# A change to a kernel

A Trainium2 kernel in raw Bass. Each change is traced through the code before it is run; then its result is given, and at the end why.

## The inputs

The reference program's inputs, by name, type and shape:

~~~text
x: float32 [4, 256, 256]
ctx_2048: float32 [4, 1601, 256]
mask_BxSx4224_bf0: bool [4, 256, 528]
L0_xattn_wq: float32 [256, 256]
L0_xattn_wk: float32 [256, 256]
L0_xattn_wv: float32 [256, 256]
L0_xattn_wo: float32 [256, 256]
L0_ffn_gate_w: float32 [32, 256]
L0_ffn_Wg: float32 [32, 256, 96]
L0_ffn_Wu: float32 [32, 256, 96]
L0_ffn_Wd: float32 [32, 96, 256]
L0_ffn_cWg: float32 [16, 256, 128]
L0_ffn_cWu: float32 [16, 256, 128]
L0_ffn_cWd: float32 [16, 128, 256]
L1_xattn_Wq: float32 [256, 2048]
L1_xattn_Wk: float32 [256, 512]
L1_xattn_Wv: float32 [256, 512]
L1_xattn_Wo: float32 [2048, 256]
L1_xattn_q_norm_w: float32 [128]
L1_xattn_k_norm_w: float32 [128]
L1_ffn_w_gate: float32 [1024, 256]
L1_ffn_w_up: float32 [1024, 256]
L1_ffn_w_down: float32 [256, 1024]
L1_ffn_ln_weight: float32 [1024]
~~~

## The kernel

This version passes the check below. Parts that the changes do not touch are left out, as marked.

~~~python
from contextlib import ExitStack
import concourse.bass as bass
from concourse import mybir
ALU = mybir.AluOpType
ACT = mybir.ActivationFunctionType
AX = mybir.AxisListType
F32 = mybir.dt.float32
F32R = mybir.dt.float32r
BF16 = mybir.dt.bfloat16
U32 = mybir.dt.uint32
P = 128
BANK = 512
HI, LO = 0, 1
# ... lines 14 to 16 left out
    def __init__(self, sem, per_round, before=0):
        self.sem, self.per_round, self.before = sem, per_round, before
    def level(self, rnd, k):
        return rnd * self.per_round + (self.before + k)
# ... lines 21 to 23 left out
    def sb(self, name, shape, dt=F32):
        return self.ctx.enter_context(self.nc.sbuf_tensor(f"{self.tag}_{name}", shape, dt))
    def ps(self, name, shape, dt=F32):
        return self.ctx.enter_context(self.nc.psum_tensor(f"{self.tag}_{name}", shape, dt))
    def sem(self, name):
        return self.ctx.enter_context(self.nc.semaphore(f"{self.tag}_{name}"))
    def counted(self, name, per_round, before=0):
        return Signal(self.sem(name), per_round, before)
def f32(ap):
    return ap.bitcast(F32)
def cached_attention(nc, x_sb, eye, half_power, x, kv_cache, wq, wk, wv, wo):
    B, S, D = x.shape
    KV = kv_cache.shape[1]
    DC = D // P
# ... lines 38 to 40 left out
    KT = FULL + 1
    COLS = KV + S
    COLS_EVEN = COLS + COLS % 2
    TILES = KT + QT
    NB = -(-COLS // BANK)
    SCALE = float(D) ** -0.5
    assert DC == 2 and QT == 2 and FULL == 12 and NB == 4
    with ExitStack() as ctx:
        r = Room(nc, ctx, "ca")
        sb, ps, sem, counted = r.sb, r.ps, r.sem, r.counted
# ... lines 51 to 67 left out
        bias = sb("bias", [P, QT])
# ... lines 69 to 73 left out
        ps_t = ps("ps_t", [P, 2, BANK])
        ps_m = ps("ps_m", [P, 2, BANK])
        def to_blocks(bank, n, m=P):
# ... lines 77 to 86 left out
        Q, K, V, M_PROBS = 0, 1, 2, 3
# ... lines 88 to 123 left out
        y_ready = counted("y_ready", 1)
        added = counted("added", QT, before=1)
# ... lines 126 to 131 left out
        def _(sp):
# ... lines 133 to 143 left out
            with sp.Fori(0, B - 1) as b:
                row = kv_cache[bass.ds(b + 1, 1), :, :]
# ... lines 146 to 166 left out
        def _(act):
# ... lines 168 to 177 left out
            def body(b, last):
                def move(m):
                    move_hi(ready.level(b, m + 1), *moves[m])
                def exp(t, k):
# ... lines 182 to 184 left out
                    nc.scalar.activation(probs[:, t, a:z], ps_s[:, :, :].rearrange("p n m -> p (n m)")[:, a:z],
                                         ACT.Exp, bias=bias[:, t:t + 1], scale=SCALE,
                                         accum_out=half_sum[:, t, k:k + 1]).then_inc(exped.sem, 1)
# ... lines 188 to 204 left out
        def _(dve):
# ... lines 206 to 214 left out
            def norm(b):
                for t in range(QT):
                    nc.vector.bn_stats(stats[:, t, :], x_sb[:, bass.ds(b * QT + t, 1), :]
                                       .rearrange("p a d -> p (a d)")).then_inc(stat.sem, 1)
                dve.wait_ge(stat.sem, stat.level(b, 2))
                nc.vector.memset(fence[:, :], 0.0)
                for t in range(QT):
                    nc.vector.bn_aggr(mean_var[:, t, :], stats[:, t, :]).then_inc(stat.sem, 1)
                dve.wait_ge(stat.sem, stat.level(b, 4))
                nc.vector.tensor_scalar(var_eps[:, :], mean_var[:, :, 1], LN_EPS, None, ALU.add
                                        ).then_inc(var_ready.sem, 1)
                dve.wait_ge(rstd_ready.sem, rstd_ready.level(b, 1))
                for t in range(QT):
                    nc.vector.tensor_scalar(xn[:, t, :], x_sb[:, bass.ds(b * QT + t, 1), :]
                                            .rearrange("p a d -> p (a d)"), mean_var[:, t, 0:1],
                                            rstd[:, t:t + 1], ALU.subtract, ALU.mult).then_inc(xn_ready.sem, 1)
# ... lines 231 to 233 left out
            def body(b, last):
# ... lines 235 to 270 left out
                for t in range(QT):
                    row = x_sb[:, bass.ds(b * QT + t, 1), :].rearrange("p a d -> p (a d)")
# ... lines 273 to 276 left out
        def _(pe):
# ... lines 278 to 289 left out
            def turn(m, b):
                if m == 0:
                    pe.wait_ge(xn_ready.sem, xn_ready.level(b, 2))
                    for c in range(DC):
                        for t in range(QT):
                            mm = nc.tensor.transpose(ps_t[:, 0, (c * QT + t) * P:(c * QT + t + 1) * P],
                                                     xn[:, t, c * P:(c + 1) * P], eye[:, :])
                elif m < TURNS - 1:
                    if m == 1:
                        pe.wait_ge(cache_in.sem, cache_in.level(b, 32))
                    c, g = (m - 1) // 3, (m - 1) % 3
                    for k in range(4):
                        mm = nc.tensor.transpose(ps_t[:, m % 2, k * P:(k + 1) * P],
                                                 cache[:, 4 * g + k, c * P:(c + 1) * P], eye[:, :])
                else:
                    for c in range(DC):
                        mm = nc.tensor.transpose(ps_t[:, 1, c * (REST + 1):c * (REST + 1) + REST],
                                                 cache[0:REST, FULL, c * P:(c + 1) * P], eye[0:REST, 0:REST])
                mm.then_inc(ready.sem, 1)
# ... lines 309 to 382 left out
def experts(nc, x_sb, eye, half_power, gate_w, wg, wu, wd, cwg, cwu, cwd):
    TT, D = x_sb.shape[1], x_sb.shape[2]
    T = TT * P
    E = gate_w.shape[0]
    I = wg.shape[2]
    CI = cwg.shape[2]
    ROUNDS = cwg.shape[0]
    U = 3
    HALVES = T // BANK
    DC = D // P
    TOP = 4
# ... lines 394 to 398 left out
    with ExitStack() as ctx:
        r = Room(nc, ctx, "ex")
        sb, ps, sem, counted = r.sb, r.ps, r.sem, r.counted
# ... lines 402 to 406 left out
        gate = sb("gate", [E, D])
# ... lines 408 to 425 left out
        silu = sb("silu", [P, HALVES, BANK])
        act_gu = sb("act_gu", [P, HALVES, BANK])
        aT = [sb(f"aT{u}", [P, 2, T], F32R) for u in range(U)]
        ps_g = ps("ps_g", [P, HALVES, BANK])
        ps_u = ps("ps_u", [P, HALVES, BANK])
        ps_y = ps("ps_y", [P, banks_y, BANK])
# ... lines 432 to 438 left out
        turned = sem("turned")
# ... lines 440 to 449 left out
        gate_ready = counted("gate_ready", U * HALVES)
        up_ready = counted("up_ready", U * HALVES)
        silu_ready = counted("silu_ready", U * HALVES)
# ... lines 453 to 456 left out
        y_ready = counted("y_ready", U * banks_y)
        added = counted("added", U * TT)
# ... lines 459 to 468 left out
        def turn(i, u):
            return ((u - 1) % U, i + 1 if u > 0 else i)
# ... lines 471 to 552 left out
        def _(dve):
            for t in range(TT):
                nc.vector.bn_stats(stats[:, t, :], x_sb[:, t, :]).then_inc(stat, 1)
# ... lines 556 to 559 left out
            nc.vector.tensor_scalar(var_eps[:, :], mean_var[:, :, 1], LN_EPS, None, ALU.add).then_inc(var_ready, 1)
            dve.wait_ge(rstd_ready, 1)
            for t in range(TT):
                nc.vector.tensor_scalar(xn[:, t, :], x_sb[:, t, :], mean_var[:, t, 0:1], rstd[:, t:t + 1],
                                        ALU.subtract, ALU.mult).then_inc(xn_ready, 1)
# ... lines 565 to 572 left out
            step = [0]
            def then(ins):
                step[0] += 1
                ins.then_inc(route, 1)
                dve.wait_ge(route, step[0])
# ... lines 578 to 600 left out
            def add(i, u):
                for t in range(TT):
                    dve.wait_ge(y_ready.sem, y_ready.level(i, u * banks_y + t // 2 + 1))
                    if t == 0:
                        dve.wait_ge(cw_ready.sem, cw_ready.level(i, u + 1))
                    nc.vector.scalar_tensor_tensor(x_sb[:, t, :], ps_y[:, t // 2, (t % 2) * D:(t % 2 + 1) * D],
                                                   cw_unit[u][:, t:t + 1], x_sb[:, t, :], ALU.mult, ALU.add
                                                   ).then_inc(added.sem, 1)
            def body(i, first, last):
                for u in range(U):
# ... lines 611 to 614 left out
                    for h in range(HALVES):
                        if not (first and u == 0):
                            dve.wait_ge(a_lo.sem, a_lo.level(i, (u - 1) * HALVES + h + 1))
                        dve.wait_ge(silu_ready.sem, silu_ready.level(i, u * HALVES + h + 1))
                        dve.wait_ge(up_ready.sem, up_ready.level(i, u * HALVES + h + 1))
# ... lines 620 to 628 left out
        def _(pe):
# ... lines 630 to 634 left out
            for c in range(DC):
                for h in range(HALVES):
# ... lines 637 to 640 left out
                    mm.then_inc(turned, 1)
# ... lines 642 to 645 left out
            mm.then_inc(turned, 1)
# ... lines 647 to 653 left out
            def gate_up(i, u, first):
                n = width[u]
                pe.wait_ge(w_lo[u].sem, w_lo[u].level(i, 1))
                for h in range(HALVES):
                    if not first:
                        pe.wait_ge(a_ready.sem, a_ready.level(i, (u - 1) * HALVES + h + 1))
                    for m, (bank, done) in enumerate(((ps_g, gate_ready), (ps_u, up_ready))):
                        for c in range(DC):
                            mm = product(bank[0:n, h, :], lambda s: w[u][:, s, (m * DC + c) * n:(m * DC + c + 1) * n],
                                         lambda s: hT[:, s, c, h * BANK:(h + 1) * BANK], c == 0, c == DC - 1)
                        mm.then_inc(done.sem, 1)
            def down(i, u, first):
                n = width[u]
                for t in range(TT):
                    if t % 4 == 0:
                        pe.wait_ge(a_lo.sem, a_lo.level(i, u * HALVES + t // 4 + 1))
                    if not first and t % 2 == 0:
                        pe.wait_ge(added.sem, added.level(i, (u - 1) * TT + t + 2))
                    mm = product(ps_y[:, t // 2, (t % 2) * D:(t % 2 + 1) * D],
                                 lambda s: aT[u][0:n, s, t * P:(t + 1) * P],
                                 lambda s: w[u][0:n, s, 2 * DC * n:2 * DC * n + D], True, True)
                    if t % 2 == 1:
                        mm.then_inc(y_ready.sem, 1)
# ... lines 677 to 685 left out
def grouped_attention(nc, x_sb, eye, half_power, encoder, wq, wk, wv, wo, q_norm_w, k_norm_w):
    TT, D = x_sb.shape[1], x_sb.shape[2]
    B, KV, _ = encoder.shape
# ... lines 689 to 691 left out
    G = wk.shape[1] // DH
    HG = wq.shape[1] // (G * DH)
    DC = D // P
    FULL = KV // P
    REST = KV - FULL * P
    KT = FULL + 1
    COLS_EVEN = KV + KV % 2
    NB = -(-KV // BANK)
    RMS_EPS = 1e-6
    STEPS = HG * QT
    KVJ = (KT + 1) // 2
    ENCJ = 6 + DC
    TB = 3
# ... lines 705 to 709 left out
    JOBS = len(key_tiles)
    RING = ("xT", "encT", "q", "kv", "qT", "kT", "pT", "y")
    ROW = [("encT", m, G) for m in (0, 3, 1, 4, 2, 5, 6, 7)]
    def step_plan(n, last):
        g, s = n // STEPS, n % STEPS
        turn = [("pT", (n - 1) * JOBS + k, 0) for k in range(JOBS)] if 1 <= n <= STEPS * G else []
# ... lines 716 to 761 left out
    with ExitStack() as ctx:
        r = Room(nc, ctx, "ga")
        sb, ps, sem, counted = r.sb, r.ps, r.sem, r.counted
# ... lines 765 to 801 left out
        ps_t = ps("ps_t", [P, TB, BANK])
# ... lines 803 to 841 left out
        class Rows:
# ... lines 843 to 846 left out
            def bank(self, e):
# ... lines 848 to 854 left out
            def before(self, e):
                return empty.sem, empty.level(self.b, self.at[e][0] - TB + 1)
        class Start(Rows):
            def __init__(self):
                self.b, self.last, self.at = 0, False, pro_at
            def bank(self, e):
# ... lines 861 to 867 left out
            def before(self, e):
# ... lines 869 to 878 left out
        def ring_parts(e, bank, p):
# ... lines 880 to 895 left out
            step, k = m // JOBS, m % JOBS
# ... lines 897 to 901 left out
        def _(sp):
# ... lines 903 to 905 left out
            def load_encoder(b):
                row = encoder[bass.ds(b, 1), :, :]
# ... lines 908 to 948 left out
        def _(pool):
# ... lines 950 to 959 left out
            def small(e, b, n):
# ... lines 961 to 965 left out
                if kind == "q_eps":
# ... lines 967 to 971 left out
                    nc.gpsimd.tensor_tensor(heads, heads, q_scale[:, :].unsqueeze(2)
                                            .broadcast_to([P, QT * HG, DH]), ALU.mult).then_inc(q_normed.sem, 1)
                if kind == "k_eps":
# ... lines 975 to 979 left out
                    nc.gpsimd.tensor_tensor(kn[:, a:z, :], kn[:, a:z, :], k_scale[:, a:z].unsqueeze(2)
                                            .broadcast_to([P, z - a, DH]), ALU.mult).then_inc(k_normed.sem, 1)
# ... lines 982 to 1005 left out
        def _(act):
            def split_in(n, k):
# ... lines 1008 to 1012 left out
                nc.scalar.activation(w_in[:, HI, a:z], w_in_raw[:, a:z], ACT.Copy).then_inc(w_in_hi.sem, 1)
            def ring(rows_, e, p):
# ... lines 1015 to 1018 left out
                bank = rows_.bank(e)
                if kind == "q":
                    for h in range(HG):
                        last_one = nc.scalar.activation(qn[:, m, h * DH:(h + 1) * DH],
                                                        ps_t[:, bank, h * DH:(h + 1) * DH], ACT.Square,
                                                        accum_out=q_sq[:, m * HG + h:m * HG + h + 1])
                elif kind == "kv":
                    tiles, top = kv_tiles(m)
                    src = ps_t[0:top, bank, 0:len(tiles) * 2 * DH].rearrange("p (t m d) -> p t m d", m=2, d=DH)
                    for i, tile in enumerate(tiles):
                        nc.scalar.activation(kn[0:top, tile, :], src[:, i, 0, :], ACT.Square,
                                             accum_out=k_sq[0:top, tile:tile + 1])
                    last_one = nc.scalar.activation(v[p][0:top, HI, tiles[0]:tiles[-1] + 1, :], src[:, :, 1, :],
                                                    ACT.Copy)
                else:
                    src, dst = ring_parts(e, bank, p)
                    scale = qk_w[:, 0:1] if kind == "kT" else 1.0
# ... lines 1036 to 1045 left out
            def body(b, last):
                row = Rows(b, last)
                def exp(n, k):
# ... lines 1049 to 1051 left out
                    nc.scalar.activation(probs[n % 2][:, a:z],
                                         ps_s[:, :, :].rearrange("p n m -> p (n m)")[:, a:z], ACT.Exp,
                                         bias=neg_max[:, n % 2:n % 2 + 1],
                                         accum_out=half_sum[:, n % 2, k:k + 1]).then_inc(exped.sem, 1)
                for n in range(N_STEPS + DRAIN):
# ... lines 1057 to 1076 left out
                    if with_out:
                        act.wait_ge(out_here.sem, out_here.level(b, u + 1))
                        if g and u % HG == 0:
                            act.wait_ge(*row.full(("y", g - 1, 0)))
                        nc.scalar.activation(oT[:, HI, u % HG, :], out_n[:, :], ACT.Copy).then_inc(out_hi.sem, 1)
                    if s in SPLIT_AT and g < G and not (last and g >= G - 2):
                        split_in(b * G + g + 2, SPLIT_AT.index(s))
                    if s == 5 and g < G:
                        if g:
                            act.wait_ge(*row.full(("y", g - 1, 0)))
                        act.wait_ge(w_out_in.sem, w_out_in.level(b * G + g, 16))
                        nc.scalar.activation(w_out[:, HI, :], w_out_raw[:, :], ACT.Copy).then_inc(w_out_hi.sem, 1)
            rows(act, body)
        @block.vector
        def _(dve):
            dve.wait_ge(norm_in, 32)
            nc.vector.tensor_tensor(qk_w[:, :], norm_w[:, 0:1], norm_w[:, 1:2], ALU.mult).then_inc(qk_ready, 1)
            dve.wait_ge(cleared, 5)
            def norm(b):
                for t in range(QT):
                    nc.vector.bn_stats(stats[:, t, :], x_sb[:, bass.ds(b * QT + t, 1), :]
                                       .rearrange("p a d -> p (a d)")).then_inc(stat.sem, 1)
                dve.wait_ge(stat.sem, stat.level(b, QT))
                nc.vector.memset(fence[:, :], 0.0)
                for t in range(QT):
                    nc.vector.bn_aggr(mean_var[:, t, :], stats[:, t, :]).then_inc(stat.sem, 1)
                dve.wait_ge(stat.sem, stat.level(b, 2 * QT))
                nc.vector.tensor_scalar(var_eps[:, :], mean_var[:, :, 1], LN_EPS, None, ALU.add
                                        ).then_inc(var_ready.sem, 1)
                dve.wait_ge(rstd_ready.sem, rstd_ready.level(b, 1))
                for t in range(QT):
                    last_one = nc.vector.tensor_scalar(xn[:, t, :], x_sb[:, bass.ds(b * QT + t, 1), :]
                                                       .rearrange("p a d -> p (a d)"), mean_var[:, t, 0:1],
                                                       rstd[:, t:t + 1], ALU.subtract, ALU.mult)
                last_one.then_inc(xn_ready.sem, 1)
            def entry(rows_, e, b, b_next, n):
# ... lines 1113 to 1123 left out
                elif kind == "y":
                    dve.wait_ge(*rows_.full(e))
                    tokens = x_sb[:, bass.ds(b * QT, QT), :]
                    nc.vector.tensor_tensor(tokens, tokens, ps_t[:, rows_.bank(e), :]
                                            .rearrange("p (t d) -> p t d", t=QT), ALU.add).then_inc(empty.sem, 1)
                else:
                    dve.wait_ge(*rows_.read(e))
                    bank = rows_.bank(e)
                    if kind == "q":
                        ins = nc.vector.tensor_copy(qn[:, m, :], ps_t[:, bank, :])
                    elif kind == "kv":
# ... lines 1135 to 1138 left out
                        ins = nc.vector.tensor_tensor(v[p][0:top, LO, at, :], src[:, :, 1, :],
                                                      f32(v[p][0:top, HI, at, :]), ALU.subtract)
                    elif kind == "kT":
                        src, dst = ring_parts(e, bank, p)
                        ins = nc.vector.scalar_tensor_tensor(dst(LO), src, qk_w[:, 0:1], f32(dst(HI)),
                                                             ALU.mult, ALU.subtract)
                    else:
                        src, dst = ring_parts(e, bank, p)
                        ins = nc.vector.tensor_tensor(dst(LO), src, f32(dst(HI)), ALU.subtract)
                    ins.then_inc(empty.sem, 1)
# ... lines 1149 to 1151 left out
            def body(b, last):
                row = Rows(b, last)
                def largest(n):
                    for k in range(NB):
                        dve.wait_ge(scores.sem, scores.level(b, n * NB + k + 1))
# ... lines 1157 to 1162 left out
                def invert(n):
                    dve.wait_ge(exped.sem, exped.level(b, 2 * n + 2))
                    nc.vector.tensor_tensor(row_sum[:, :], half_sum[:, n % 2, 0:1], half_sum[:, n % 2, 1:2],
                                            ALU.add).then_inc(summed.sem, 1)
                    dve.wait_ge(summed.sem, summed.level(b, n + 1))
                    nc.vector.reciprocal(inv_sum[:, n % 4:n % 4 + 1], row_sum[:, :]).then_inc(inverted.sem, 1)
                for n in range(N_STEPS + DRAIN):
# ... lines 1170 to 1180 left out
                    for e in plans[last][n]:
                        entry(row, e, b, b + 1, b * G + e[2])
            rows(dve, body)
        @block.tensor
        def _(pe):
# ... lines 1186 to 1190 left out
            def ring(rows_, e, b_next, n):
# ... lines 1192 to 1194 left out
                bank = rows_.bank(e)
                out = ps_t[:, bank, :]
                if rows_.place(e) >= TB or rows_.at is not pro_at:
                    pe.wait_ge(*rows_.before(e))
# ... lines 1199 to 1241 left out
                elif kind == "pT":
                    step, k = m // JOBS, m % JOBS
                    pe.wait_ge(exped.sem, exped.level(rows_.b, 2 * step + k // 2 + 1))
                    for i, tile in enumerate(key_tiles[k]):
                        top = P if tile < FULL else REST
                        mm = nc.tensor.transpose(out[0:top, i * P:(i + 1) * P],
                                                 probs[step % 2][:, tile * P:tile * P + top], eye[:, :])
# ... lines 1249 to 1259 left out
            def body(b, last):
                row = Rows(b, last)
                def score(n):
                    g, s = n // STEPS, n % STEPS
                    h, t, p = s // QT, s % QT, g % 2
                    for k in range(NB):
                        if s == 0 and k == 0:
                            pe.wait_ge(*(row.empty(("kT", JOBS - 1, g)) if g else (empty.sem, empty.level(b, 0))))
                        if n and k in (0, 2):
                            pe.wait_ge(exped.sem, exped.level(b, 2 * (n - 1) + k // 2 + 1))
                        a, z = k * BANK, min((k + 1) * BANK, COLS_EVEN)
# ... lines 1271 to 1273 left out
                def weigh(u, k):
                    if k == 0:
                        pe.wait_ge(*row.empty(("pT", (2 * u + 1) * JOBS + JOBS - 1, 0)))
# ... lines 1277 to 1291 left out
                for n in range(N_STEPS + DRAIN):
# ... lines 1293 to 1299 left out
                    for e in plans[last][n]:
                        if with_values and e[0] == "pT":
                            weigh(u, e[1] % JOBS)
                        ring(row, e, b + 1, b * G + e[2])
# ... lines 1304 to 1306 left out
def bit_ffn(nc, x_sb, eye, half_power, w_gate, w_up, w_down, ln_weight):
    TT, D = x_sb.shape[1], x_sb.shape[2]
    I = w_gate.shape[0]
    DC, IC = D // P, I // P
    NB = I // BANK
    EPS, RMS_EPS = 1e-5, 1e-6
    TOP, BOTTOM = 127.0, -128.0
# ... lines 1314 to 1320 stand in the diff
        sb, ps, sem, counted = r.sb, r.ps, r.sem, r.counted
        w_raw = sb("w_raw", [P, W, K])
        w_abs = sb("w_abs", [P, K])
        w_clip = sb("w_clip", [P, W, K])
        w_sign = sb("w_sign", [P, W, K], BF16)
        wT = sb("wT", [P, W, K], BF16)
        abs_sum = sb("abs_sum", [P, W])
        ones = sb("ones", [P, P])
        eye_b = sb("eye_b", [P, P], BF16)
        w_mean = sb("w_mean", [P, W])
        w_scale = sb("w_scale", [P, W])
        ln_w = sb("ln_w", [P, I])
# ... lines 1333 to 1335 left out
        rstd = sb("rstd", [P, TT])
        xn = sb("xn", [P, TT, D])
        x_max = sb("x_max", [P, TT])
        x_inv = sb("x_inv", [P, TT])
        x_scale = sb("x_scale", [P, TT])
        gate_unit = sb("gate_unit", [P, TT])
# ... lines 1342 to 1360 stand in the diff
        ps_y = ps("ps_y", [P, 2, BANK])
        w_in = [sem(f"w_in{n}") for n in range(W)]
        ln_in = sem("ln_in")
# ... lines 1364 to 1369 stand in the diff
        w_turned = sem("w_turned")
        w_here = sem("w_here")
        stat = sem("stat")
        var_ready = sem("var_ready")
        rstd_ready = sem("rstd_ready")
        x_rounded = sem("x_rounded")
# ... lines 1376 to 1395 stand in the diff
            for n, src in enumerate((w_gate, w_up, w_down)):
                sp.dma_start(w_raw[:, n, :].rearrange("p (a d) -> p a d", d=src.shape[1]),
                             src.rearrange("(a p) d -> p a d", p=P)).then_inc(w_in[n], 16)
            sp.dma_start(ln_w[:, :], ln_weight.rearrange("(a i) -> a i", a=1).broadcast_to([P, I])
                         ).then_inc(ln_in, 16)
        @block.gpsimd
        def _(pool):
            nc.gpsimd.memset(ones[:, :], 1.0).then_inc(ones_set, 1)
# ... lines 1404 to 1414 stand in the diff
                act.wait_ge(w_in[n], 16)
                if n:
                    act.wait_ge(abs_ready, n)
                nc.scalar.activation(w_abs[:, :], w_raw[:, n, :], ACT.Abs, accum_out=abs_sum[:, n:n + 1]
                                     ).then_inc(abs_ready, 1)
            act.wait_ge(x_rounded, 1)
            nc.scalar.activation(xq[:, :, :], xn[:, :, :], ACT.Copy, bias=-ROUND).then_inc(x_quantized, 1)
# ... lines 1422 to 1447 stand in the diff
            def then(ins):
                count[0] += 1
                ins.then_inc(prep, 1)
                dve.wait_ge(prep, count[0])
            for t in range(TT):
                nc.vector.bn_stats(stats[:, t, :], x_sb[:, t, :]).then_inc(stat, 1)
# ... lines 1454 to 1457 left out
            nc.vector.tensor_scalar(var_eps[:, :], mean_var[:, :, 1], LN_EPS, None, ALU.add).then_inc(var_ready, 1)
            dve.wait_ge(rstd_ready, 1)
            for t in range(TT):
                last_one = nc.vector.tensor_scalar(xn[:, t, :], x_sb[:, t, :], mean_var[:, t, 0:1], rstd[:, t:t + 1],
                                                   ALU.subtract, ALU.mult)
            then(last_one)
            then(nc.vector.tensor_reduce(x_max[:, :], xn[:, :, :], AX.X, ALU.max, apply_absolute_value=True))
            then(nc.vector.tensor_scalar(x_max[:, :], x_max[:, :], EPS, None, ALU.max))
            then(nc.vector.reciprocal(x_inv[:, :], x_max[:, :]))
            then(nc.vector.tensor_scalar(x_scale[:, :], x_inv[:, :], TOP, None, ALU.mult))
            for t in range(TT):
                last_one = nc.vector.tensor_scalar(xn[:, t, :], xn[:, t, :], x_scale[:, t:t + 1], TOP,
                                                   ALU.mult, ALU.min)
            then(last_one)
            nc.vector.tensor_scalar(xn[:, :, :], xn[:, :, :], BOTTOM, ROUND, ALU.max, ALU.add).then_inc(x_rounded, 1)
# ... lines 1473 to 1478 stand in the diff
                nc.vector.tensor_scalar(w_clip[:, n, :], w_clip[:, n, :], -1.0, ROUND, ALU.max, ALU.add
                                        ).then_inc(w_clipped, 1)
            then(nc.vector.tensor_scalar(gate_unit[:, :], x_max[:, :], w_mean[:, 0:1], 1.0 / TOP, ALU.mult, ALU.mult))
            then(nc.vector.tensor_scalar(up_unit[:, :], x_max[:, :], w_mean[:, 1:2], 1.0 / TOP, ALU.mult, ALU.mult))
            for c in range(DC):
                dve.wait_ge(x_turned, c + 1)
                nc.vector.tensor_copy(xqT[:, c, :], ps_t[:, c, :]).then_inc(x_here, 1)
            for m in range(2 * W):
# ... lines 1487 to 1551 stand in the diff
            pe.wait_ge(abs_ready, W)
            nc.tensor.matmul(ps_y[:, 0, 0:W], ones[:, :], abs_sum[:, :], start=True, stop=True
                             ).then_inc(mean_ready, 1)
            pe.wait_ge(x_quantized, 1)
            for c in range(DC):
                for t in range(TT):
                    mm = nc.tensor.transpose(ps_t[:, c, t * P:(t + 1) * P], xq[:, t, c * P:(c + 1) * P], eye_b[:, :])
                mm.then_inc(x_turned, 1)
            for m in range(2 * W):
# ... lines 1561 to 1565 left out
                    pe.wait_ge(w_here, m - 1)
                for k in range(IC):
                    if n < 2:
                        src = w_sign[:, n, :].rearrange("p (a d) -> p a d", d=D)[:, k, half * P:(half + 1) * P]
                    else:
                        chunk, o = (half * IC + k) // DC, k % DC
                        src = w_sign[:, n, :].rearrange("p (a i) -> p a i", i=I)[:, o, chunk * P:(chunk + 1) * P]
# ... lines 1573 to 1606 stand in the diff
    TT = B * S // P
    with ExitStack() as ctx:
        r = Room(nc, ctx, "all")
        x_sb = r.sb("x", [P, TT, D])
        eye = r.sb("eye", [P, P])
        half_power = r.sb("half_power", [P, 16])
        eye_zero = r.sem("eye_zero")
        stored = r.sem("stored")
        with nc.Block() as block:
            @block.gpsimd
            def _(pool):
                nc.gpsimd.memset(half_power[:, :], -0.5)
# ... lines 1619 to 1622 left out
        cached_attention(nc, x_sb, eye, half_power, x, ctx_2048, wq, wk, wv, wo)
        experts(nc, x_sb, eye, half_power, gate_w, wg, wu, wd, cwg, cwu, cwd)
        grouped_attention(nc, x_sb, eye, half_power, ctx_2048, wq1, wk1, wv1, wo1, qw, kw)
        bit_ffn(nc, x_sb, eye, half_power, w_gate, w_up, w_down, ln_weight)
        with nc.Block() as block:
            @block.sync
            def _(sp):
                sp.dma_start(out.rearrange("b (t p) d -> p (b t) d", p=P), x_sb[:, :, :]).then_inc(stored, 16)
# ... lines 1631 to 1650 left out
~~~

## The check

Each version is built for the chip and then run in the instruction-level simulator with its race detector on. The run must end, and the outputs must be finite and agree with the reference within bounds. A version can fail by a data race, a semaphore race, a deadlock, NaN or inf, wrong values, a read of memory that it has not written, or a refusal by the build. The simulator fills memory that was never written with NaN and refuses most reads of bytes that still belong to an earlier tile. The race detector takes semaphore waits and drains, with what follows from them, as order. Queue order serves between TensorE's matmuls and transposes, except in the row-tile case below; on another engine it does not order a compute instruction's write after an earlier compute instruction's read, whatever the distance. It also counts as data races, when nothing orders them, two engines on one PSUM bank and 32-partition quadrant, reads included; two matmuls from different row tiles of one tiling mode into one bank and quadrant; and two Pool instructions in which different Q7 cores both read or both write the same 16 partitions, the cores being counted from each operand's start partition. A wait on an engine's compute instruction covers its earlier compute instructions. Most reads of SBUF or PSUM bytes last written under another tensor's name are refused, padding included.

## Change 1, to the kernel above

~~~diff
--- before.py
+++ after.py
@@ -1314,7 +1314,6 @@
     ROUND = 1.5 * 2.0 ** 23
     K = D * I // P
     W = 3
-    TILES = 4
     assert DC == 2 and IC == 8 and NB == 2 and TT == 8
     with ExitStack() as ctx:
         r = Room(nc, ctx, "bf")
@@ -1342,19 +1341,20 @@
         up_unit = sb("up_unit", [P, TT])
         xq = sb("xq", [P, TT, D], BF16)
         xqT = sb("xqT", [P, DC, TT * P], BF16)
-        silu = [sb(f"silu{i}", [P, I]) for i in range(TILES)]
-        h_squares = [sb(f"h_squares{i}", [P, I]) for i in range(TILES)]
-        h = [sb(f"h{i}", [P, I]) for i in range(TILES)]
-        hq = [sb(f"hq{i}", [P, I], BF16) for i in range(TILES)]
-        hqT = [sb(f"hqT{i}", [P, IC, P], BF16) for i in range(TILES)]
-        h_sq = sb("h_sq", [P, TILES])
-        h_var = sb("h_var", [P, TILES])
-        h_rstd = sb("h_rstd", [P, TILES])
-        h_max = sb("h_max", [P, TILES])
-        h_lim = sb("h_lim", [P, TILES])
-        h_inv = sb("h_inv", [P, TILES])
-        h_scale = sb("h_scale", [P, TILES])
-        down_unit = sb("down_unit", [P, TILES])
+        h = [sb(f"h{k}", [P, I]) for k in range(TT)]
+        hl = [sb(f"hl{k}", [P, I]) for k in range(TT)]
+        silu = hl
+        hq = [sb(f"hq{k}", [P, I], BF16) for k in range(4)] * 2
+        hqT = [sb(f"hqT{k}", [P, IC, P], BF16) for k in range(TT)]
+        h_squares = sb("h_squares", [P, I])
+        h_sq = sb("h_sq", [P, TT])
+        h_var = sb("h_var", [P, TT])
+        h_rstd = sb("h_rstd", [P, TT])
+        h_max = sb("h_max", [P, TT])
+        h_lim = sb("h_lim", [P, TT])
+        h_inv = sb("h_inv", [P, TT])
+        h_scale = sb("h_scale", [P, TT])
+        down_unit = sb("down_unit", [P, TT])
         ps_g = ps("ps_g", [P, NB, BANK])
         ps_u = ps("ps_u", [P, NB, BANK])
         ps_t = ps("ps_t", [P, 2, 2 * BANK], BF16)
@@ -1364,6 +1364,7 @@
         ones_set = sem("ones_set")
         abs_ready = sem("abs_ready")
         mean_ready = sem("mean_ready")
+        mean_here = sem("mean_here")
         prep = sem("prep")
         w_clipped = sem("w_clipped")
         w_signed = sem("w_signed")
@@ -1376,20 +1377,24 @@
         x_quantized = sem("x_quantized")
         x_turned = sem("x_turned")
         x_here = sem("x_here")
-        N = TILES
-        gu_ready = counted("gu_ready", N)
-        silu_ready = counted("silu_ready", N)
-        gated = counted("gated", N, before=1)
-        squared = counted("squared", N)
-        h_var_ready = counted("h_var_ready", N)
-        h_rstd_ready = counted("h_rstd_ready", N)
-        step = counted("step", 7 * N)
-        rounded = counted("rounded", N)
-        quantized = counted("quantized", N)
-        turned = counted("turned", N)
-        here = counted("here", N)
-        y_ready = counted("y_ready", N)
-        added = counted("added", N, before=1)
+        gate_ready = sem("gate_ready")
+        up_ready = sem("up_ready")
+        silu_ready = sem("silu_ready")
+        gated = sem("gated")
+        squared = sem("squared")
+        weighted = sem("weighted")
+        h_var_ready = sem("h_var_ready")
+        h_rstd_ready = sem("h_rstd_ready")
+        small = sem("small")
+        scale_ready = sem("scale_ready")
+        unit_ready = sem("unit_ready")
+        rounded = sem("rounded")
+        clipped = sem("clipped")
+        quantized = sem("quantized")
+        turned = sem("turned")
+        here = sem("here")
+        y_ready = sem("y_ready")
+        added = sem("added")
         block = ctx.enter_context(nc.Block())
         @block.sync
         def _(sp):
@@ -1404,11 +1409,25 @@
             nc.gpsimd.tensor_copy(eye_b[:, :], eye[:, :]).then_inc(ones_set, 1)
             pool.wait_ge(var_ready, 1)
             nc.gpsimd.tensor_tensor(rstd[:, :], var_eps[:, :], half_power[:, 0:TT], ALU.pow).then_inc(rstd_ready, 1)
-            with pool.Fori(0, TT // TILES) as i:
-                for k in range(TILES):
-                    pool.wait_ge(h_var_ready.sem, h_var_ready.level(i, k + 1))
-                    nc.gpsimd.tensor_tensor(h_rstd[:, k:k + 1], h_var[:, k:k + 1], half_power[:, 0:1], ALU.pow
-                                            ).then_inc(h_rstd_ready.sem, 1)
+            pool.wait_ge(ln_in, 16)
+            pool.wait_ge(mean_here, 1)
+            for k in range(TT):
+                one = slice(k, k + 1)
+                pool.wait_ge(gated, k + 1)
+                nc.gpsimd.tensor_tensor(hl[k][:, :], h[k][:, :], ln_w[:, :], ALU.mult).then_inc(weighted, 1)
+                pool.wait_ge(squared, k + 1)
+                nc.gpsimd.tensor_scalar(h_var[:, one], h_sq[:, one], 1.0 / I, RMS_EPS, ALU.mult, ALU.add
+                                        ).then_inc(h_var_ready, 1)
+                pool.wait_ge(h_var_ready, k + 1)
+                nc.gpsimd.tensor_tensor(h_rstd[:, one], h_var[:, one], half_power[:, 0:1], ALU.pow
+                                        ).then_inc(h_rstd_ready, 1)
+                if k:
+                    pool.wait_ge(scale_ready, k)
+                    nc.gpsimd.tensor_scalar(down_unit[:, k - 1:k], h_lim[:, k - 1:k], w_mean[:, 2:3], 1.0 / TOP,
+                                            ALU.mult, ALU.mult).then_inc(unit_ready, 1)
+            pool.wait_ge(scale_ready, TT)
+            nc.gpsimd.tensor_scalar(down_unit[:, TT - 1:TT], h_lim[:, TT - 1:TT], w_mean[:, 2:3], 1.0 / TOP,
+                                    ALU.mult, ALU.mult).then_inc(unit_ready, 1)
         @block.scalar
         def _(act):
             for n in range(W):
@@ -1422,26 +1441,31 @@
             for n in range(W):
                 act.wait_ge(w_clipped, n + 1)
                 nc.scalar.activation(w_sign[:, n, :], w_clip[:, n, :], ACT.Copy, bias=-ROUND).then_inc(w_signed, 1)
-            with act.Fori(0, TT // TILES) as i:
-                def gate(k):
-                    act.wait_ge(gu_ready.sem, gu_ready.level(i, k + 1))
-                    nc.scalar.activation(silu[k][:, :], ps_g[:, :, :].rearrange("p n m -> p (n m)"), ACT.Silu,
-                                         scale=gate_unit[:, bass.ds(i * TILES + k, 1)]).then_inc(silu_ready.sem, 1)
-                gate(0)
-                for k in range(TILES + 1):
-                    if k < TILES:
-                        act.wait_ge(gated.sem, gated.level(i, k + 1))
-                        nc.scalar.activation(h_squares[k][:, :], h[k][:, :], ACT.Square, accum_out=h_sq[:, k:k + 1]
-                                             ).then_inc(squared.sem, 1)
-                    if k + 1 < TILES:
-                        gate(k + 1)
-                    if k:
-                        act.wait_ge(rounded.sem, rounded.level(i, k))
-                        nc.scalar.activation(hq[k - 1][:, :], h[k - 1][:, :], ACT.Copy, bias=-ROUND
-                                             ).then_inc(quantized.sem, 1)
-                        act.wait_ge(turned.sem, turned.level(i, k))
-                        nc.scalar.activation(hqT[k - 1][:, :, :].rearrange("p a b -> p (a b)"),
-                                             ps_t[:, (k - 1) % 2, :], ACT.Copy).then_inc(here.sem, 1)
+            def silu_of(k):
+                act.wait_ge(gate_ready, k + 1)
+                nc.scalar.activation(silu[k][:, :], ps_g[:, :, :].rearrange("p n m -> p (n m)"), ACT.Silu,
+                                     scale=gate_unit[:, k:k + 1]).then_inc(silu_ready, 1)
+            def square(k):
+                act.wait_ge(gated, k + 1)
+                nc.scalar.activation(h_squares[:, :], h[k][:, :], ACT.Square, accum_out=h_sq[:, k:k + 1]
+                                     ).then_inc(squared, 1)
+            def to_round(k):
+                act.wait_ge(scale_ready, k + 1)
+                nc.scalar.activation(hl[k][:, :], hl[k][:, :], ACT.Copy, scale=h_scale[:, k:k + 1], bias=ROUND
+                                     ).then_inc(rounded, 1)
+            def to_bf16(k):
+                act.wait_ge(clipped, k + 1)
+                nc.scalar.activation(hq[k][:, :], hl[k][:, :], ACT.Copy, bias=-ROUND).then_inc(quantized, 1)
+            silu_of(0)
+            for k in range(TT + 2):
+                if k < TT:
+                    square(k)
+                if k + 1 < TT:
+                    silu_of(k + 1)
+                if 0 <= k - 2 < TT:
+                    to_bf16(k - 2)
+                if 0 <= k - 1 < TT:
+                    to_round(k - 1)
         @block.vector
         def _(dve):
             count = [0]
@@ -1473,6 +1497,7 @@
             dve.wait_ge(mean_ready, 1)
             then(nc.vector.tensor_scalar(w_mean[:, :], ps_y[:, 0, 0:W], 1.0 / (D * I), EPS, ALU.mult, ALU.max))
             then(nc.vector.reciprocal(w_scale[:, :], w_mean[:, :]))
+            dve.sem_inc(mean_here, 1)
             for n in range(W):
                 then(nc.vector.tensor_scalar(w_clip[:, n, :], w_raw[:, n, :], w_scale[:, n:n + 1], 1.0,
                                              ALU.mult, ALU.min))
@@ -1487,65 +1512,50 @@
                 dve.wait_ge(w_turned, m + 1)
                 nc.vector.tensor_copy(wT[:, m // 2, (m % 2) * I:(m % 2 + 1) * I], ps_t[:, m % 2, :]
                                       ).then_inc(w_here, 1)
-            dve.wait_ge(ln_in, 16)
-            dve.sem_inc(gated.sem, 1)
-            dve.sem_inc(added.sem, 1)
-            with dve.Fori(0, TT // TILES) as i:
-                steps = [0]
-                def then_inc_step(ins):
-                    steps[0] += 1
-                    ins.then_inc(step.sem, 1)
-                def next_reads():
-                    dve.wait_ge(step.sem, step.level(i, steps[0]))
-                def gate(k):
-                    dve.wait_ge(silu_ready.sem, silu_ready.level(i, k + 1))
-                    nc.vector.scalar_tensor_tensor(h[k][:, :], ps_u[:, :, :].rearrange("p n m -> p (n m)"),
-                                                   up_unit[:, bass.ds(i * TILES + k, 1)], silu[k][:, :],
-                                                   ALU.mult, ALU.mult).then_inc(gated.sem, 1)
-                def mean_square(k):
-                    dve.wait_ge(squared.sem, squared.level(i, k + 1))
-                    nc.vector.tensor_scalar(h_var[:, k:k + 1], h_sq[:, k:k + 1], 1.0 / I, RMS_EPS, ALU.mult, ALU.add
-                                            ).then_inc(h_var_ready.sem, 1)
-                def add(k):
-                    dve.wait_ge(y_ready.sem, y_ready.level(i, k + 1))
-                    row = x_sb[:, bass.ds(i * TILES + k, 1), :].rearrange("p a d -> p (a d)")
-                    nc.vector.scalar_tensor_tensor(row, ps_y[:, k % 2, 0:D], down_unit[:, k:k + 1], row,
-                                                   ALU.mult, ALU.add).then_inc(added.sem, 1)
-                def norm(k):
-                    dve.wait_ge(h_rstd_ready.sem, h_rstd_ready.level(i, k + 1))
-                    then_inc_step(nc.vector.scalar_tensor_tensor(h[k][:, :], h[k][:, :], h_rstd[:, k:k + 1],
-                                                                 ln_w[:, :], ALU.mult, ALU.mult))
-                    next_reads()
-                    then_inc_step(nc.vector.tensor_reduce(h_max[:, k:k + 1], h[k][:, :], AX.X, ALU.max,
-                                                          apply_absolute_value=True))
-                def quantize(k):
-                    one = slice(k, k + 1)
-                    next_reads()
-                    then_inc_step(nc.vector.tensor_scalar(h_lim[:, one], h_max[:, one], EPS, None, ALU.max))
-                    next_reads()
-                    then_inc_step(nc.vector.reciprocal(h_inv[:, one], h_lim[:, one]))
-                    next_reads()
-                    then_inc_step(nc.vector.tensor_scalar(h_scale[:, one], h_inv[:, one], TOP, None, ALU.mult))
-                    next_reads()
-                    then_inc_step(nc.vector.tensor_scalar(h[k][:, :], h[k][:, :], h_scale[:, one], TOP,
-                                                          ALU.mult, ALU.min))
-                    next_reads()
-                    nc.vector.tensor_scalar(h[k][:, :], h[k][:, :], BOTTOM, ROUND, ALU.max, ALU.add
-                                            ).then_inc(rounded.sem, 1)
-                    then_inc_step(nc.vector.tensor_scalar(down_unit[:, one], h_lim[:, one], w_mean[:, 2:3],
-                                                          1.0 / TOP, ALU.mult, ALU.mult))
-                    next_reads()
-                for k in range(TILES + 2):
-                    if k < TILES:
-                        gate(k)
-                    if 1 <= k <= TILES:
-                        norm(k - 1)
-                    if k < TILES:
-                        mean_square(k)
-                    if 1 <= k <= TILES:
-                        quantize(k - 1)
-                    if k >= 2:
-                        add(k - 2)
+            def gate(k):
+                dve.wait_ge(silu_ready, k + 1)
+                dve.wait_ge(up_ready, k + 1)
+                nc.vector.scalar_tensor_tensor(h[k][:, :], ps_u[:, :, :].rearrange("p n m -> p (n m)"),
+                                               up_unit[:, k:k + 1], silu[k][:, :], ALU.mult, ALU.mult
+                                               ).then_inc(gated, 1)
+            def limit(k):
+                one = slice(k, k + 1)
+                dve.wait_ge(weighted, k + 1)
+                nc.vector.tensor_reduce(h_max[:, one], hl[k][:, :], AX.X, ALU.max, apply_absolute_value=True
+                                        ).then_inc(small, 1)
+                dve.wait_ge(small, 3 * k + 1)
+                dve.wait_ge(h_rstd_ready, k + 1)
+                nc.vector.tensor_scalar(h_lim[:, one], h_max[:, one], h_rstd[:, one], EPS, ALU.mult, ALU.max
+                                        ).then_inc(small, 1)
+                dve.wait_ge(small, 3 * k + 2)
+                nc.vector.reciprocal(h_inv[:, one], h_lim[:, one]).then_inc(small, 1)
+                dve.wait_ge(small, 3 * k + 3)
+                nc.vector.tensor_scalar(h_scale[:, one], h_inv[:, one], h_rstd[:, one], TOP, ALU.mult, ALU.mult
+                                        ).then_inc(scale_ready, 1)
+            def clip(k):
+                dve.wait_ge(rounded, k + 1)
+                nc.vector.tensor_scalar(hl[k][:, :], hl[k][:, :], ROUND + TOP, ROUND + BOTTOM, ALU.min, ALU.max
+                                        ).then_inc(clipped, 1)
+            def bring(k):
+                dve.wait_ge(turned, k + 1)
+                nc.vector.tensor_copy(hqT[k][:, :, :].rearrange("p a b -> p (a b)"), ps_t[:, k % 2, :]
+                                      ).then_inc(here, 1)
+            def add(k):
+                dve.wait_ge(y_ready, k + 1)
+                dve.wait_ge(unit_ready, k + 1)
+                nc.vector.scalar_tensor_tensor(x_sb[:, k, :], ps_y[:, k % 2, 0:D], down_unit[:, k:k + 1],
+                                               x_sb[:, k, :], ALU.mult, ALU.add).then_inc(added, 1)
+            for k in range(TT + 4):
+                if k < TT:
+                    gate(k)
+                if 0 <= k - 2 < TT:
+                    clip(k - 2)
+                if 0 <= k - 1 < TT:
+                    limit(k - 1)
+                if 0 <= k - 3 < TT:
+                    bring(k - 3)
+                if 0 <= k - 4 < TT:
+                    add(k - 4)
         @block.tensor
         def _(pe):
             pe.wait_ge(ones_set, 2)
@@ -1573,34 +1583,39 @@
                     mm = nc.tensor.transpose(ps_t[:, m % 2, k * P:(k + 1) * P], src, eye_b[:, :])
                 mm.then_inc(w_turned, 1)
             pe.wait_ge(w_here, 2 * W)
-            with pe.Fori(0, TT // TILES) as i:
-                def gate_up(k):
-                    pe.wait_ge(gated.sem, gated.level(i, k))
-                    for w, bank in ((0, ps_g), (1, ps_u)):
-                        for n in range(NB):
-                            for c in range(DC):
-                                mm = nc.tensor.matmul(bank[:, n, :], xqT[:, c, bass.ds((i * TILES + k) * P, P)],
-                                                      wT[:, w, c * I + n * BANK:c * I + (n + 1) * BANK],
-                                                      start=c == 0, stop=c == DC - 1)
-                    mm.then_inc(gu_ready.sem, 1)
-                def down(k):
-                    pe.wait_ge(quantized.sem, quantized.level(i, k + 1))
-                    for c in range(IC):
-                        mm = nc.tensor.transpose(ps_t[:, k % 2, c * P:(c + 1) * P], hq[k][:, c * P:(c + 1) * P],
-                                                 eye_b[:, :])
-                    mm.then_inc(turned.sem, 1)
-                    pe.wait_ge(here.sem, here.level(i, k + 1))
-                    pe.wait_ge(added.sem, added.level(i, max(k - 1, 0)))
-                    for c in range(IC):
-                        mm = nc.tensor.matmul(ps_y[:, k % 2, 0:D], hqT[k][:, c, :], wT[:, 2, c * D:(c + 1) * D],
-                                              start=c == 0, stop=c == IC - 1)
-                    mm.then_inc(y_ready.sem, 1)
-                gate_up(0)
-                gate_up(1)
-                for k in range(TILES):
-                    if k + 2 < TILES:
-                        gate_up(k + 2)
-                    down(k)
+            def gate_up(k):
+                for weights, bank, done in ((0, ps_g, gate_ready), (1, ps_u, up_ready)):
+                    if k:
+                        pe.wait_ge(*((silu_ready, k), (gated, k))[weights])
+                    for n in range(NB):
+                        for c in range(DC):
+                            mm = nc.tensor.matmul(bank[:, n, :], xqT[:, c, k * P:(k + 1) * P],
+                                                  wT[:, weights, c * I + n * BANK:c * I + (n + 1) * BANK],
+                                                  start=c == 0, stop=c == DC - 1)
+                    mm.then_inc(done, 1)
+            def turn(k):
+                pe.wait_ge(quantized, k + 1)
+                if k >= 2:
+                    pe.wait_ge(here, k - 1)
+                for c in range(IC):
+                    mm = nc.tensor.transpose(ps_t[:, k % 2, c * P:(c + 1) * P], hq[k][:, c * P:(c + 1) * P],
+                                             eye_b[:, :])
+                mm.then_inc(turned, 1)
+            def down(k):
+                pe.wait_ge(here, k + 1)
+                if k >= 2:
+                    pe.wait_ge(added, k - 1)
+                for c in range(IC):
+                    mm = nc.tensor.matmul(ps_y[:, k % 2, 0:D], hqT[k][:, c, :], wT[:, 2, c * D:(c + 1) * D],
+                                          start=c == 0, stop=c == IC - 1)
+                mm.then_inc(y_ready, 1)
+            for k in range(TT + 3):
+                if k < TT:
+                    gate_up(k)
+                if 0 <= k - 2 < TT:
+                    turn(k - 2)
+                if 0 <= k - 3 < TT:
+                    down(k - 3)
 def build(nc, x, ctx_2048, wq, wk, wv, wo, gate_w, wg, wu, wd, cwg, cwu, cwd, wq1, wk1, wv1, wo1, qw, kw,
           w_gate, w_up, w_down, ln_weight, out):
     B, S, D = x.shape
~~~

### Trace

1. Hunks in order.
- `TILES` goes.
- SBUF: eight `h`, eight `hl` with `silu = hl`, four `hq` listed twice, eight `hqT`, one `h_squares`, small columns `TT` wide.
- Semaphores: `mean_here` is added and plain semaphores replace the counted ones.
- Pool: unrolled loop with `weighted`, `h_var_ready`, `h_rstd_ready`, `unit_ready`.
- ACT: `silu_of`, `square`, `to_round`, `to_bf16` over `TT + 2` trips.
- DVE: `sem_inc(mean_here, 1)`, then `gate`, `clip`, `limit`, `bring`, `add` over `TT + 4` trips.
- PE: `gate_up`, `turn`, `down` over `TT + 3` trips on `ps_g`, `ps_u`, `ps_t`, `ps_y`.

2. Does SBUF still fit? K = 256*1024/128 = 2048. Weights: `w_raw` 24576, `w_abs` 8192, `w_clip` 24576, `w_sign` 12288, `wT` 12288, together 81920. `ln_w` 4096, `xn` 8192, `xq` 4096, `xqT` 4096 and `x_sb` 8192 bring 110592. `h` and `hl` add 65536, `hq` 8192, `hqT` 16384, `h_squares` 4096, giving 204800. `ones`, `eye_b`, `eye`, `half_power` add 1344 and the small columns under 1 KiB. That is about 206.9 thousand bytes against roughly 212992 usable (the Trainium skill's SBUF page gives 208 KiB). Lines 1333 to 1335 are unseen, and probably hold the statistics columns counted here. PSUM stays at 2+2+2+2 banks of 2 KiB.

3. Can the aliased `silu[k]` and `hl[k]` collide? `silu_of(k)` writes the buffer and `gate(k)` reads it after `dve.wait_ge(silu_ready, k + 1)`. Pool overwrites it only after `pool.wait_ge(gated, k + 1)`. The bytes carry one name, `hl{k}`, so that order closes both hazards.

4. `h_squares` is written by ACT eight times. Is square(k+1) ordered after square(k)? It waits for `gated` k+2. `gate(k+1)` had waited for `silu_ready` k+2, an ACT instruction after square(k), and a wait on an engine's compute instruction covers its earlier compute instructions. Ordered.

5. `hq[k+4]` is `hq[k]`. `to_bf16(k+4)` waits for `clipped` k+5. DVE issues `clip(k+4)` on trip k+6, after `bring(k)` on trip k+3 had waited for `turned` k+1. The transposes that read the old contents are therefore finished.

6. Small chain in `limit(k)`: `small` reaches 3k+1 after the reduce, 3k+2 after `h_lim`, 3k+3 after the reciprocal, and each next reader waits for that value. k=0 gives 1, 2, 3; k=3 gives 10, 11, 12; k=7 gives 22, 23, 24. `h_scale` increments `scale_ready` to k+1. The algebra holds: the maximum of |h*ln_w| times a positive rstd is the old maximum, and the scale carries rstd into the product.

7. `to_round(k)` runs in place after `scale_ready` k+1, which follows the DVE reduce of `hl[k]` and the Pool write. `clip(k)` waits for `rounded` k+1 and `to_bf16(k)` for `clipped` k+1. Scale is a [P,1] pointer and bias an immediate; this ACTIVATE takes both. `ROUND + TOP` and `ROUND + BOTTOM` are exact fp32 integers.

8. PSUM reuse. `gate_up(k)` waits for `silu_ready` k before `ps_g` and `gated` k before `ps_u`. `turn(k)` waits for `here` k-1 for its `ps_t` bank, and `down(k)` for `added` k-1 for its `ps_y` bank. The old weight transposes in `ps_t` are covered by `pe.wait_ge(w_here, 2 * W)`.

9. Does the interleaving of the queues always progress? Printed orders:
- ACT: silu_of(0); trip 0: square(0), silu_of(1); trip 1: square(1), silu_of(2), to_round(0); trip 2: square(2), silu_of(3), to_bf16(0), to_round(1).
- PE: trip 0: gate_up(0); trip 1: gate_up(1); trip 2: gate_up(2), turn(0); trip 3: gate_up(3), turn(1), down(0).
- DVE: trip 0: gate(0); trip 1: gate(1), limit(0); trip 2: gate(2), clip(0), limit(1); trip 3: gate(3), clip(1), limit(2), bring(0).

10. Trips 0 and 1. gate_up(0) raises `gate_ready` and `up_ready` to 1; silu_of(0) raises `silu_ready` to 1; gate(0) raises `gated` to 1. gate_up(1) passes with `silu_ready` 1 and `gated` 1, so `gate_ready` becomes 2. silu_of(1) and gate(1) follow, then gate_up(2) passes at 2 and 2 and makes `gate_ready` 3. silu_of(2) needs 3 and runs. Pool gives `weighted` 1 and `h_rstd_ready` 1, limit(0) gives `scale_ready` 1, and to_round(0) gives `rounded` 1.

11. Trip 2. gate(2) raises `gated` to 3, clip(0) raises `clipped` to 1, square(2) runs. ACT then stands at silu_of(3), `act.wait_ge(gate_ready, k + 1)`, needing `gate_ready` >= 4. Only gate_up(0), (1) and (2) have run, each with one `mm.then_inc(done, 1)` per semaphore, so the value is 3.

12. Who would make it 4? gate_up(3), on PE trip 3. Ahead of it in the PE stream is turn(0), which starts with `pe.wait_ge(quantized, k + 1)`, needing 1. The sole increment of `quantized` is in `to_bf16`, and to_bf16(0) stands behind silu_of(3) on ACT: `silu_of(k + 1)` precedes `to_bf16(k - 2)` in the loop body. ACT waits for PE and PE waits for ACT. `clipped` being 1 does not help, since ACT never reaches its wait.

13. Could another instruction break the circle? `gate_ready` is raised only in `gate_up` and `quantized` only in `to_bf16`; neither is preset. The queue waits block the streams in program order. DVE finishes limit(1) and stops at gate(3), which needs `silu_ready` 4. Pool stops at k=3 on `gated` 4. Nothing remains that could move.

14. Remaining places. `mean_here` is raised after `then(...)` has waited for `w_mean`. `down_unit` is read after `unit_ready` k+1, which Pool reaches one trip later without needing add(k). Neither changes the picture.

15. Weighing: no race, space fault or illegal operand shows on the printed lines before trip 2. The circle silu_of(3) -> gate_up(3) -> turn(0) -> to_bf16(0) -> silu_of(3) holds on every schedule. The forecast is a deadlock in `bit_ffn`, with `gate_ready` at 3 and `quantized` at 0.

Verdict before the run: it deadlocks (chance of passing: 3 in 100).

### Result

The version deadlocked.

~~~text
DeadlockException: Deadlock detected!
simulate(): machine quiescent with 64 timeline(s) still parked — deadlock:
  core 0 I-13445: parked on SemWait { wait: SyncWait { sync_type: semaphore, id: 217, ant_name: Some("bf_gated"), wait_mode: sem_ge_imm, wait_value: Some(4), wait_reg: None }, receive_overhead_ns: 35 }
  core 0 I-13519: parked on SemWait { wait: SyncWait { sync_type: semaphore, id: 214, ant_name: Some("bf_gate_ready"), wait_mode: sem_ge_imm, wait_value: Some(4), wait_reg: None }, receive_overhead_ns: 8 }
[cut]
~~~

## Trying a fix

Steps 11 and 12 found it: I-13519 is silu_of(3) wanting `bf_gate_ready` 4, and I-13445, wanting `bf_gated` 4, fits Pool at step 13; the rest is cut. `to_bf16(k - 2)` must precede `silu_of(k + 1)` on ACT, which keeps PE's order.

~~~diff
--- before.py
+++ after.py
@@ -1461,8 +1461,8 @@
                 if k < TT:
                     square(k)
+                if 0 <= k - 2 < TT:
+                    to_bf16(k - 2)
                 if k + 1 < TT:
                     silu_of(k + 1)
-                if 0 <= k - 2 < TT:
-                    to_bf16(k - 2)
                 if 0 <= k - 1 < TT:
                     to_round(k - 1)
~~~

On trip k, to_bf16(k-2) needs only clip(k-2), which follows gate(k) and the previous trip's to_round. It frees turn(k-2), then gate_up(k+1), then silu_of(k+1). down(k-3) needs bring(k-3) behind limit(k-1), whose Pool inputs rest on square(k-1). No circle remains through the tail. Square(k) still precedes silu_of(k+1), so `h_squares` stays ordered. The risk is a later race or value fault that the stop hid. Chance of passing: 90 in 100.

The patched version passed the check.

The run confirms that the circle is gone and that it hid no second fault from the check; the patched version was not run on a chip. The patch cures the fault and adds no order that was not already forced, since PE already held `gate_up(k + 1)` behind `turn(k - 2)`. It is not the only cure: running `turn` one trip later on PE, after `gate_up(3)`, would also break the circle.

## Why change 1 failed

The rule is in the code: each block's waits stand in program order and each of these semaphores has one producer. Before the change PE likewise ran `gate_up(k + 2)` before `down(k)`, but ACT put `gate(k + 1)` ahead of the quantization of tile k - 1, whose `down(k - 1)` stands after `gate_up(k + 1)` on PE. The change moved ACT's quantization one trip later, to tile k - 2, and left `turn` where `down` had been. A chip would hang too: the Trainium skill's TensorE page lets only LDWEIGHTS be pulled ahead, so no matmul of `gate_up(3)` passes `turn(0)`.

The trace in hindsight. Steps 11 and 12 decided it and hold; step 13 also placed Pool rightly. Step 2 leaned on lines 1333 to 1335, left out; the build reached simulation, which settles its doubt about space. The patched version keeps the buffers, aliases and waits of steps 3 to 8 and shifts only the ACT order, and the check found no fault in them.

To carry over. When software-pipelined loops on several engines are offset by different numbers of trips, write out each engine's order for the trips that fill the pipeline, the first full trip and the trips that drain it, and follow every wait to its producer. Check whether the producer stands, directly or through other engines, behind a wait that needs something later on the waiting engine.
